# A change to a kernel

A Trainium2 kernel in raw Bass. Each change is traced through the code before it is run; then its result is given, and at the end why.

## The inputs

From the reference program:

~~~python
kernel_name = 'mk_hybrid_d2_jaxref_r8_86ac23'
~~~

The reference program's inputs, by name, type and shape:

~~~text
L0_attn_a_x: float32 [4, 512, 128]
L0_attn_a_Wq: float32 [1024, 128]
L0_attn_a_Wk: float32 [1024, 128]
L0_attn_a_Wv: float32 [1024, 128]
L0_attn_a_Wg: float32 [8, 128]
L0_attn_a_bg: float32 [8]
L0_attn_a_Wo: float32 [128, 1024]
L0_attn_a_qk_gain: float32 []
L0_attn_b_norm1_w: float32 [128]
L0_attn_b_norm2_w: float32 [128]
L0_attn_b_g_wq: float32 [128, 128]
L0_attn_b_g_kv_down: float32 [128, 32]
L0_attn_b_g_k_up: float32 [32, 32]
L0_attn_b_g_v_up: float32 [32, 32]
L0_attn_b_g_wo: float32 [128, 128]
L0_attn_b_l_wq: float32 [128, 128]
L0_attn_b_l_wk: float32 [128, 32]
L0_attn_b_l_wv: float32 [128, 32]
L0_attn_b_l_wo: float32 [128, 128]
L0_ffn_wqkv: float32 [2, 128, 1536]
L0_ffn_q_scale: float32 [2, 64]
L0_ffn_k_scale: float32 [2, 64]
L0_ffn_wo: float32 [2, 512, 128]
L0_ffn_ln_g: float32 [2, 128]
L0_ffn_ln_b: float32 [2, 128]
L0_ffn_w1: float32 [2, 128, 682]
L0_ffn_b1: float32 [2, 682]
L0_ffn_w2: float32 [2, 341, 128]
L0_ffn_b2: float32 [2, 128]
L1_attn_a_Wq: float32 [128, 128]
L1_attn_a_Wk: float32 [128, 128]
L1_attn_a_Wv: float32 [128, 128]
L1_attn_a_Wfc: float32 [128, 128]
L1_attn_b_ln_gamma: float32 [128]
L1_attn_b_ln_beta: float32 [128]
L1_attn_b_q_gamma: float32 [64]
L1_attn_b_k_gamma: float32 [64]
L1_attn_b_w_q: float32 [128, 128]
L1_attn_b_w_k: float32 [128, 128]
L1_attn_b_w_v: float32 [128, 128]
L1_attn_b_w_o: float32 [128, 128]
L1_attn_b_b_o: float32 [128]
L1_ffn_Ws: float32 [8, 128]
L1_ffn_bs: float32 [8]
L1_ffn_W1: float32 [8, 128, 128]
L1_ffn_b1: float32 [8, 128]
L1_ffn_W2: float32 [8, 128, 128]
L1_ffn_b2: float32 [8, 128]
~~~

## The kernel

This version passes the check below. Parts that the changes do not touch are left out, as marked.

~~~python
from contextlib import ExitStack
import numpy as np
import concourse.bass as bass
from concourse import mybir
STAGES = 8
ALU = mybir.AluOpType
ACT = mybir.ActivationFunctionType
F32 = mybir.dt.float32
U32 = mybir.dt.uint32
AX = mybir.AxisListType.X
P = 128
PAIR = 8
NP = 2
NB = 4
S = 512
NT = S // P
D = 128
HA, CH = 8, 64
HEADS = NB * HA
HF, DF = 8, 64
# ... lines 21 to 27 left out
HB = NG * NR
LW = 32
E = 8
TT = NB * NT
# ... lines 32 to 62 left out
    both = lambda a: np.concatenate([a, a], 1)
# ... lines 64 to 89 left out
def program(nc, x_in, w_in, c_in, r_in, out, scratch, c_at):
# ... lines 91 to 93 left out
    with ExitStack() as ctx:
        def sb(name, shape, dt=F32):
            return ctx.enter_context(nc.sbuf_tensor(name, shape, dt))
        Wt, Ct, Rt = sb("weights", [P, w_cols]), sb("consts", [P, c_cols]), sb("rows", [P, r_cols])
        def W(name, a=0, b=None):
            at, w = w_at[name]
            return Wt[:, at + a:at + (w if b is None else b)]
        def C(name, a=0, b=None):
            at, w = c_at[name]
            return Ct[:, at + a:at + (w if b is None else b)]
# ... lines 104 to 106 left out
        ident = C("ident")
        ps = ctx.enter_context(nc.psum_tensor("ps", [P, 8, 512], F32))
# ... lines 109 to 111 left out
        X = sb("X", [P, TT, D])
        XB = sb("XB", [P, 2 * NT, D])
        Y = sb("Y", [P, TT, D])
        stats = sb("stats", [P, TT, 6])
        mv = sb("mv", [P, TT, 2])
        rstd = sb("rstd", [P, 80])
        xT = sb("xT", [P, S])
        tabs = sb("tabs", [P, 2, 4, NT * DF])
        arena = sb("arena", [P, 24576])
        taken = [0]
        def carve(n):
            at = taken[0]
            taken[0] += n
            assert taken[0] <= 24576, taken
            return arena[:, at:at + n]
# ... lines 127 to 138 left out
        small = sb("small", [P, 6, 16])
# ... lines 140 to 159 left out
        g_ss = sb("g_ss", [P, 2, 16])
        g_small = sb("g_small", [P, 4, 8])
        g_mn, g_ri, g_rs = g_small[:, 0, :], g_small[:, 1, :], g_small[:, 2:4, :]
        g_rstd = sb("g_rstd", [P, 2, NT])
# ... lines 164 to 177 left out
        b_ri = sb("b_ri", [P, NR, NT, NG])
        b_ms, b_rs = sb("b_ms", [P, NT]), sb("b_rs", [P, 84])
# ... lines 180 to 187 left out
        c_w = carve(384)
        c_sums = sb("c_sums", [P, 2, HB])
        c_nm = sb("c_nm", [P, NT])
        taken[0] = 0
        m_xT, m_qT, m_kT = (carve(2 * 512).rearrange("p (z t) -> p z t", z=2) for _ in range(3))
        m_v = carve(2 * 512).rearrange("p (z j d) -> p z j d", z=2, j=NT)
        m_sq = carve(1024)
# ... lines 195 to 202 stand in the diff
        e_xT = carve(512)
        e_xs = carve(2048).rearrange("p (c t) -> p c t", c=NB)
        e_acc = carve(2048).rearrange("p (i d) -> p i d", i=TT)
        e_h = carve(1024).rearrange("p (z t) -> p z t", z=2)
        e_small = carve(6 * 128).rearrange("p (k i e) -> p k i e", k=6, i=TT)
        e_lg, e_ex, e_pr, e_oh, e_cand, e_pos = (e_small[:, k] for k in range(6))
        e_pre = carve((TT + 1) * E).rearrange("p (i e) -> p i e", e=E)
        e_m = carve(6 * 16).rearrange("p (k i) -> p k i", k=6)
        e_rstd, e_nm = (carve(TT) for _ in range(2))
        e_eo = carve(8)
        e_rt = sb("e_rt", [P, TT], U32)
        e_idx = sb("e_idx", [P, TT], U32)
        names = """lent0 lent1 lent2 lent3 ln_out pow_in pow_out dve_step act_step stage_end
            a_zero a_xT_ps a_xT a_gate_ps a_gate_in a_decay a_gsum a_spans a_gamma a_qk a_sq a_ss a_rn a_qn a_kn a_qt a_qT
            a_kt a_kT a_s a_st a_max a_exp a_raw a_sum a_p a_pt a_pT a_cross a_y a_add a_v a_vin a_wT_ps a_wT a_vo_ps a_vo
# ... lines 218 to 225 stand in the diff
        for stage in ("b_", "c_", "m_"):
            sems.update(zip([n for n in names if n[:2] == stage], [sems[n] for n in lent]))
        s = type("Sems", (), sems)
        batch_go = ctx.enter_context(nc.semaphore("batch_go"))
        batch_done = ctx.enter_context(nc.semaphore("batch_done"))
        batch_seen = ctx.enter_context(nc.semaphore("batch_seen"))
# ... lines 232 to 237 left out
        e_names = """e_b2_rows e_var e_root e_nm e_ln e_xT_ps e_xT_in e_lg_ps e_shift e_expd e_probs e_route e_xsT_ps e_xsT_in
            e_rank_ps e_rank_in e_idx_in e_up e_relu e_down e_acc_in e_tile e_kept e_sent
            e_b2_0 e_b2_1 e_b2_2 e_b2_3 e_back0 e_back1 e_back2 e_back3""".split()
# ... lines 241 to 243 left out
        g_names = """zero ln var root4 yt hin pq pk sqq sqk rk rq ss ka qa root qt kt qin kin s ttr exp pt pin
            v vin vx0 vx1 vx2 vx3 pv os ot oin out add sh h2 hnt hnin gate gin val gelu mid b2 down y dve_step pool_step""".split()
# ... lines 246 to 263 left out
        def need(eng, sem, n):
            if n > 0:
                eng.wait_ge(sem, n)
        @block.tensor
        def _(pe):
            mm, tr = pe.matmul, pe.transpose
            def transposes(bank, src):
                for j in range(NT):
                    last = tr(ps[:, bank, j * P:(j + 1) * P], src(j), ident)
                return last
            def linear_attention():
                def fold_weights(half):
                    for k in range(4):
                        h = 4 * half + k
                        last = tr(ps[:, 3, k * P:(k + 1) * P], W("a_qkv", 2048 + h * P, 2048 + (h + 1) * P), ident)
# ... lines 279 to 281 left out
                    for k in range(4):
                        h = 4 * half + k
                        last = mm(ps[:, 4, k * P:(k + 1) * P], a_wT[:, k, :], W("a_wo", h * P, (h + 1) * P),
# ... lines 285 to 290 left out
                def gates():
                    pe.wait_ge(s.a_xT, NB)
                    for i in range(TT):
                        last = mm(ps[:, 5, i * HA:(i + 1) * HA], a_xT[:, i // NT, i % NT * P:(i % NT + 1) * P], W("a_wg"),
                                  start=True, stop=True)
                    last.then_inc(s.a_gate_ps, 1)
                def decays():
                    pe.wait_ge(s.a_decay, 1)
                    for k, name in enumerate(("half0", "ones", "cross")):
                        last = mm(ps[:, 5, P * k + P:P * k + 2 * P], C(name), a_gate, start=True, stop=True)
                    last.then_inc(s.a_gsum, 1)
                def project_qk(n):
# ... lines 303 to 305 left out
                    both = W("a_qkv", 0, 2048).rearrange("p (c n) -> p c n", c=2)[:, :, h * P:(h + 1) * P]
# ... lines 307 to 353 left out
                def mix(n):
# ... lines 355 to 360 left out
                    for i in range(NT):
                        for j in range(i, NT):
                            last = mm(ps[:, 6, j * P:(j + 1) * P], a_mt[:, n % 2, i, (j - i) * P:(j - i + 1) * P],
                                      a_v[:, n % 4, i, :], start=h == i == j == 0, stop=h == HA - 1,
                                      skip_group_check=True)
# ... lines 366 to 394 left out
            def prepare(k, i):
# ... lines 396 to 406 left out
                elif i == 2 and glob:
                    pe.wait_ge(s.b_hT, k + 1)
                    need(pe, s.b_kT_in, k)
                    mm(ps[0:32, lo + 1, :], W("b_down"), xT[:, :], start=True, stop=True).then_inc(s.b_lat_ps, 1)
# ... lines 411 to 432 left out
            def windows(F):
                n0, m0 = TILES * F, GROUPS * F
                pe.wait_ge(gs.zero, F + 1)
                def scores(n, t):
# ... lines 437 to 442 left out
                    for i in range(4):
                        for hf in range(2):
                            rows = slice(64 * hf, 64 * hf + 64)
# ... lines 446 to 506 left out
                def turn_out(n):
                    N = n0 + n
                    pe.wait_ge(gs.os, N + 1)
                    pe.wait_ge(gs.vin, n0 + tiles_by(n + 3))
                    need(pe, gs.add, N)
                    for c in range(4):
                        last = tr(ps[:, 2, c * P:(c + 1) * P], g_os[:, c * P:(c + 1) * P], ident)
                    last.then_inc(gs.ot, 1)
# ... lines 515 to 586 left out
            def small_heads():
                unit = lambda U: (U // NR, U % NR, U < 16)
                def scores(U, j, gp):
# ... lines 590 to 596 left out
                    for hh in range(2):
                        rows = slice(64 * gp + 32 * hh, 64 * gp + 32 * hh + 32)
# ... lines 599 to 601 left out
                def values(U, j):
# ... lines 603 to 608 left out
                    for g in range(NG):
                        rows = slice(32 * g, 32 * g + 32)
# ... lines 611 to 642 left out
            def head_attention():
                def project(u):
# ... lines 645 to 648 left out
                    mm(ps[:, u % 2, 0:384], c_xT[:, z % 2, j * P:(j + 1) * P], c_w, start=True, stop=True)\
                        .then_inc(s.c_qkv, 1)
                def sum_products(u):
                    pe.wait_ge(s.c_prod, u + 1)
                    need(pe, s.c_shift, u - 1)
                    for d in range(HD):
                        last = mm(ps[:, 2 + u % 2, 0:256], ident, c_prod[:, u % 2, d, :], start=d == 0, stop=d == HD - 1)
# ... lines 656 to 660 left out
                def rows_out(z):
                    pe.wait_ge(s.c_os, NT * z + NT)
                    need(pe, s.c_oT, z)
                    transposes(5, lambda j: c_os[:, z % 2, j, :]).then_inc(s.c_oT_ps, 1)
                    pe.wait_ge(s.c_oT, z + 1)
                    need(pe, s.c_add, z)
                    for j in range(NT):
                        last = mm(ps[:, 6, j * P:(j + 1) * P], c_oT[:, j * P:(j + 1) * P], W("c_fc"),
                                  start=True, stop=True)
                    last.then_inc(s.c_out, 1)
                for t in range(-3, TT + 3):
# ... lines 672 to 678 left out
                    if t >= 6 and (t - 6) % NT == 0:
                        rows_out((t - 6) // NT)
            def full_attention():
                def turn_x(z):
                    pe.wait_ge(gs.ln, 5 * NB + z + 1)
                    need(pe, s.m_vin, z)
                    transposes(7, lambda j: Y[:, NT * z + j, :]).then_inc(s.m_xT_ps, 1)
                def project_qk(z):
                    pe.wait_ge(s.m_xT, z + 1)
                    need(pe, s.m_qT, z)
                    need(pe, s.m_kT, z)
                    for c in range(2):
                        for j in range(NT):
                            last = mm(ps[:, 5 + c, j * P:(j + 1) * P], m_xT[:, z % 2, j * P:(j + 1) * P],
                                      W("d_qkv", 128 * c, 128 * c + 128), start=True, stop=True)
                    last.then_inc(s.m_qk, 1)
                def project_v(z):
                    need(pe, s.m_vin, z)
                    for j in range(NT):
                        last = mm(ps[:, 7, j * P:(j + 1) * P], m_xT[:, z % 2, j * P:(j + 1) * P],
                                  W("d_qkv", 2 * P, 3 * P), start=True, stop=True)
                    last.then_inc(s.m_v, 1)
                def turn_qk(z):
                    pe.wait_ge(s.m_norm, z + 1)
                    transposes(5, lambda j: m_qn[:, j, :]).then_inc(s.m_tq, 1)
                    transposes(6, lambda j: m_kn[:, j, :]).then_inc(s.m_tk, 1)
                def scores(n):
                    z, i = n // NT, n % NT
                    pe.wait_ge(s.m_qT, z + 1)
                    pe.wait_ge(s.m_kT, z + 1)
                    need(pe, s.m_exp, n)
                    for h in range(2):
                        rows = slice(DF * h, DF * h + DF)
                        last = mm(ps[:, h, :], m_qT[rows, z % 2, i * P:(i + 1) * P], m_kT[rows, z % 2, :],
                                  start=True, stop=True)
                    last.then_inc(s.m_s, 1)
                def turn_probs(n):
                    pe.wait_ge(s.m_exp, n + 1)
                    need(pe, s.m_pT_a, n)
                    need(pe, s.m_pT_b, n)
                    for h in range(2):
                        for j in range(NT):
                            last = tr(ps[:, 2 + h, j * P:(j + 1) * P], m_p[:, n % 2, h, j * P:(j + 1) * P], ident)
                    last.then_inc(s.m_tp, 1)
                def values(n):
                    z = n // NT
                    pe.wait_ge(s.m_pT_a, n + 1)
# ... lines 726 to 752 stand in the diff
                        turn_x((t + 5) // NT)
                    if before_batch(t, 4):
                        project_qk((t + 4) // NT)
                    if before_batch(t, 2):
                        project_v((t + 2) // NT)
                    if rows_at(t - 1):
                        values(t - 1)
            def experts(k):
# ... lines 761 to 765 left out
                def logits(c):
# ... lines 767 to 770 left out
                    for j in range(NT):
                        last = mm(ps[:, 2, E * j:E * j + E], e_xT[:, j * P:(j + 1) * P], W("e_ws"), start=True, stop=True)
# ... lines 773 to 777 left out
                def ranks(c):
# ... lines 779 to 781 left out
                    mm(ps[:, 2, 64:96], C("before"), oh, start=True, stop=True)
                    mm(ps[:, 2, 96:128], C("ones"), oh, start=True, stop=True).then_inc(es.e_rank_ps, 1)
                def up(q):
# ... lines 785 to 788 left out
                    mm(ps[:, 4 + q % 2, :], W("e_w1", 128 * e, 128 * e + 128), e_xs[:, c, :],
                       start=True, stop=True).then_inc(es.e_up, 1)
                def down(q):
# ... lines 792 to 794 left out
                    for j in range(NT):
                        last = mm(ps[:, 6 + q % 2, j * P:(j + 1) * P], e_h[:, q % 2, j * P:(j + 1) * P],
                                  W("e_w2", 128 * e, 128 * e + 128), start=True, stop=True)
# ... lines 798 to 854 left out
        def _(act):
            steps_done = Count()
            after = chain(act, s.act_step, steps_done)
            copy = lambda o, i: act.activation(o, i, ACT.Copy)
            def linear_attention():
                def keep_x(z):
                    act.wait_ge(s.a_xT_ps, z + 1)
                    copy(a_xT[:, z, :], ps[:, 7 - z % 2, :]).then_inc(s.a_xT, 1)
# ... lines 863 to 872 left out
                def exps(n):
# ... lines 874 to 876 left out
                    for j in range(NT):
                        last = act.activation(a_e[:, j, :], a_sc[:, j, :], ACT.Exp, bias=nma[:, c + j:c + j + 1],
                                              scale=-1.0, accum_out=rsa[:, c + j:c + j + 1])
# ... lines 880 to 886 left out
                def fold_weights(half):
                    act.wait_ge(s.a_wT_ps, half + 1)
                    need(act, s.a_vo_ps, half)
                    copy(a_wT, ps[:, 3, :].rearrange("p (h d) -> p h d", h=4)).then_inc(s.a_wT, 1)
# ... lines 891 to 893 left out
                def keep_q(n):
                    act.wait_ge(s.a_qt, n + 1)
                    need(act, s.a_st, n - 1)
                    copy(a_qT[:, n % 2, :], ps[:, 2, :]).then_inc(s.a_qT, 1)
                def keep_k(n):
                    act.wait_ge(s.a_kt, n + 1)
                    need(act, s.a_st, n - 1)
                    copy(a_kT[:, n % 2, :], ps[:, 2, :]).then_inc(s.a_kT, 1)
                def squares(n):
                    act.wait_ge(s.a_qk, n + 1)
                    need(act, s.a_ss, n)
                    act.activation(a_sq[:, :, 0:P], ps[:, 0:2, :].rearrange("p b (i d) -> p (b i) d", d=P), ACT.Square,
                                   scale=float(P) ** -0.5)\
                        .then_inc(s.a_sq, 1)
                def keep_probs(n):
                    act.wait_ge(s.a_pt, n + 1)
                    need(act, s.a_y, n - 1)
                    copy(a_mt[:, n % 2, :, 0:P], ps[:, 2, :].rearrange("p (j t) -> p j t", j=NT)).then_inc(s.a_pT, 1)
                def keep_values(n):
                    act.wait_ge(s.a_v, n + 1)
                    need(act, s.a_y, n - 3)
                    copy(a_v[:, n % 4], ps[:, 7, :].rearrange("p (j d) -> p j d", j=NT)).then_inc(s.a_vin, 1)
# ... lines 916 to 940 left out
            def prepare(k, i):
# ... lines 942 to 946 left out
                elif i == 3 and glob:
# ... lines 948 to 950 left out
                    copy(b_latT[0:32, :], ps[0:32, lo + 1, :]).then_inc(s.b_lat_in, 1)
                elif i == 7:
                    act.wait_ge(s.b_ss, k + 1)
                    after(act.activation(b_rs[:, :], b_rs[:, :], ACT.Ln))
                    act.activation(b_rs[:, :], b_rs[:, :], ACT.Exp, scale=-0.5).then_inc(s.b_rn, 1)
                elif i == 13:
                    act.wait_ge(s.b_tps, k + 1)
                    copy(b_qT[:, k % 2], ps[:, lo, :]).then_inc(s.b_qT_in, 1)
            def windows(F):
# ... lines 960 to 967 left out
                def keep_values(n):
# ... lines 969 to 973 left out
                    copy(g_v[:, j, :], ps[:, 2, :]).then_inc(gs.vin, 1)
                def keep_qk(n):
# ... lines 976 to 978 left out
                    copy(g_qT, ps[:, 6, :].rearrange("p (c t) -> p c t", c=4)).then_inc(gs.qin, 1)
# ... lines 980 to 982 left out
                def keep_out(n):
# ... lines 984 to 986 left out
                    copy(g_oT, ps[:, 2, :].rearrange("p (c t) -> p c t", c=4)).then_inc(gs.oin, 1)
# ... lines 988 to 1002 left out
                def keep_h(g):
# ... lines 1004 to 1006 left out
                    copy(g_hT[64:128, g % 2, 1:S], ps[64:128, 3, 0:S - 1]).then_inc(gs.hin, 1)
                def keep_hn(g):
# ... lines 1009 to 1011 left out
                    act.activation(g_hnT, ps[:, 7, :], ACT.Identity, scale=W("f_cols", 8 * l, 8 * l + 1),
                                   bias=W("f_cols", 8 * l + 1, 8 * l + 2)).then_inc(gs.hnin, 1)
# ... lines 1014 to 1052 left out
            def small_heads():
                def finish(U, j):
                    k = (U - 5) // NR
                    if U % NR == 1 and 0 <= k < 2 * NB and j == 2:
                        act.wait_ge(s.b_oT_ps, k + 1)
                        copy(b_oT, ps[:, 7, :]).then_inc(s.b_oT_in, 1)
                for U in range(34):
                    k, glob = U // NR, U < 16
                    for j in range(NT):
                        if U < 32:
                            for gp in range(2):
# ... lines 1064 to 1068 left out
                                act.activation(b_p[:, U % 2, 2 * gp:2 * gp + 2, at:at + n], ps[:, b:b + 2, 0:n],
                                               ACT.Exp, scale=float(HD) ** -0.5).then_inc(s.b_exp, 1)
# ... lines 1071 to 1073 left out
            def head_attention():
                def norm_out(z):
                    act.wait_ge(s.c_nm, z + 1)
                    for j in range(NT):
                        last = act.activation(Y[:, NT * z + j, :], X[:, NT * z + j, :], ACT.Identity,
                                              scale=g_rstd[:, 0, j:j + 1], bias=c_nm[:, j:j + 1])
                    last.then_inc(gs.ln, 1)
                def keep_kv(u):
                    act.wait_ge(s.c_qkv, u + 1)
                    need(act, s.c_mix, u - 3)
                    copy(c_kv[:, u % 4, :], ps[:, u % 2, 128:384]).then_inc(s.c_kv, 1)
                def exps(u):
                    act.wait_ge(s.c_shift, u + 1)
                    act.activation(c_e[:, u % 2], c_e[:, u % 2], ACT.Exp, scale=float(HD) ** -0.5).then_inc(s.c_exp, 1)
                copy(c_w[:, 0:256].rearrange("p (b d h) -> p b d h", b=2, h=HB),
                     W("c_qkv", 0, 256).rearrange("p (b h d) -> p b d h", b=2, h=HB))
                copy(c_w[:, 256:384], W("c_qkv", 256, 384)).then_inc(s.c_w, 1)
                for t in range(-4, TT + 3):
                    z = (t + 4) // NT
                    if (t + 4) % NT == 0 and z < NB:
                        norm_out(z)
                    z = (t + 3) // NT
                    if (t + 3) % NT == 0 and 0 <= z < NB:
                        act.wait_ge(s.c_xT_ps, z + 1)
                        need(act, s.c_qkv, NT * (z - 1))
                        copy(c_xT[:, z % 2, :], ps[:, 4, :]).then_inc(s.c_xT, 1)
                    if 0 <= t + 1 < TT:
                        keep_kv(t + 1)
                    if t >= 6 and (t - 6) % NT == 0:
# ... lines 1103 to 1105 left out
                        copy(c_oT, ps[:, 5, :]).then_inc(s.c_oT, 1)
                    if 0 <= t - 1 < TT:
                        exps(t - 1)
            def full_attention():
                scale = float(DF) ** -0.5
                def keep_x(z):
                    act.wait_ge(s.m_xT_ps, z + 1)
                    need(act, s.m_v, z - 1)
                    act.activation(m_xT[:, z % 2, :], ps[:, 7, :], ACT.Identity, scale=W("d_cols", 0, 1),
                                   bias=W("d_cols", 1, 2)).then_inc(s.m_xT, 1)
                def squares(z):
                    act.wait_ge(s.m_qk, z + 1)
                    need(act, s.m_ss, z)
                    act.activation(m_sq.rearrange("p (b n) -> p b n", b=2), ps[:, 5:7, :], ACT.Square)\
                        .then_inc(s.m_sq, 1)
                def keep_values(z):
                    act.wait_ge(s.m_v, z + 1)
                    need(act, s.m_pv, NT * (z - 1))
                    copy(m_v[:, z % 2], ps[:, 7, :].rearrange("p (j d) -> p j d", j=NT)).then_inc(s.m_vin, 1)
                def keep_q(z):
                    act.wait_ge(s.m_tq, z + 1)
                    need(act, s.m_s, NT * (z - 1))
                    act.activation(m_qT[:, z % 2, :], ps[:, 5, :], ACT.Copy, scale=W("d_cols", 2, 3)).then_inc(s.m_qT, 1)
                def exps(n):
# ... lines 1130 to 1148 stand in the diff
                    if rows_at(t - 1):
                        keep_probs(t - 1)
                    if rows_at(t):
                        exps(t)
                    if before_batch(t, 1):
                        keep_q((t + 1) // NT)
                    if before_batch(t, 5):
# ... lines 1156 to 1160 left out
            def experts(k):
                b, n = NB * k, E * NB
                def norm(c):
                    act.wait_ge(es.e_nm, b + c + 1)
                    for i in range(NT * c, NT * c + NT):
                        last = act.activation(e_xl[:, i, :], X[:, i, :], ACT.Identity,
                                              scale=e_rstd[:, i:i + 1], bias=e_nm[:, i:i + 1])
                    last.then_inc(es.e_ln, 1)
                def keep_xT(c):
                    act.wait_ge(es.e_xT_ps, b + c + 1)
                    need(act, es.e_lg_ps, b + c)
                    copy(e_xT[:, :], ps[:, 0, :]).then_inc(es.e_xT_in, 1)
# ... lines 1173 to 1176 left out
                def keep_routed(c):
                    act.wait_ge(es.e_xsT_ps, b + c + 1)
                    copy(e_xs[:, c, :], ps[:, 1, :]).then_inc(es.e_xsT_in, 1)
# ... lines 1180 to 1187 left out
                for q in range(n):
# ... lines 1189 to 1192 left out
                    act.activation(e_h[:, q % 2, :], ps[:, 4 + q % 2, :], ACT.Relu, bias=W("e_b1", q % E, q % E + 1))\
# ... lines 1194 to 1242 left out
        def _(dve):
# ... lines 1244 to 1248 left out
            tt, ts, stt = dve.tensor_tensor, dve.tensor_scalar, dve.scalar_tensor_tensor
# ... lines 1250 to 1266 left out
            def wide(ap, shape, axis):
                return ap.unsqueeze(axis).broadcast_to(shape)
# ... lines 1269 to 1290 left out
            def linear_attention():
# ... lines 1292 to 1330 left out
                def normalise(n):
# ... lines 1332 to 1338 left out
                    tt(a_kn, view(1), wide(root[:, 1], [P, NT, P], 2), ALU.mult).then_inc(s.a_kn, 1)
# ... lines 1340 to 1362 left out
                def add_rows(z):
                    dve.wait_ge(s.a_y, HA * (z + 1))
                    tt(stream(z), stream(z), ps[:, 6, :].rearrange("p (j d) -> p j d", j=NT), ALU.add)\
                        .then_inc(s.a_add, 1)
# ... lines 1367 to 1403 left out
            def prepare(k, i):
# ... lines 1405 to 1424 left out
                elif i == 6:
# ... lines 1426 to 1428 left out
                    stt(ss, ss, 1.0 / HD, wide(b_ms[:, :], [P, NT, 20], 2), ALU.mult, ALU.add).then_inc(s.b_ss, 1)
# ... lines 1430 to 1455 left out
            def windows(F):
                n0, m0 = TILES * F, GROUPS * F
                heads = lambda t: t.rearrange("p (h d) -> p h d", h=HF)
                def norm_out(n):
                    N = n0 + n
                    dve.wait_ge(gs.pv, N + 1)
                    need(dve, gs.ot, N)
                    tt(heads(g_os), heads(ps[:, 3, :]), wide(g_ri, [P, HF, DF], 2), ALU.mult).then_inc(gs.os, 1)
# ... lines 1464 to 1474 left out
                def rope(src, low, tabs_at, l, j, done):
                    table = lambda i: wide(tabs[:, l, i, j * DF:(j + 1) * DF], [P, HF, DF], 1)
                    tt(heads(low[0]), heads(src), table(tabs_at), ALU.mult)
                    tt(heads(low[1]), heads(src), table(tabs_at + 1), ALU.mult).then_inc(done, 1)
# ... lines 1479 to 1567 left out
            def small_heads():
# ... lines 1569 to 1575 left out
                def finish(U, j):
# ... lines 1577 to 1581 left out
                    if j == 1 and 0 <= V < 32:
# ... lines 1583 to 1589 left out
                        tt(b_os[:, :, :, r, :], o[:, :, :, 0:HD], wide(b_ri[:, r], [P, NT, NG, HD], 3), ALU.mult)\
                            .then_inc(s.b_div, 1)
                    k = (U - 5) // NR
                    if U % NR == 1 and 0 <= k < 2 * NB and j == 3:
                        dve.wait_ge(s.b_out, k + 1)
                        to = stream(k) if k < NB else X[:, NT * (k - NB):NT * (k - NB) + NT, :]
# ... lines 1596 to 1608 left out
            def head_attention():
                heads = lambda ap: ap.rearrange("p (d h) -> p d h", h=HB)
                full = [P, HD, HB, HB]
                def products(u):
                    dve.wait_ge(s.c_kv, u + 1)
                    need(dve, s.c_s, u - 1)
                    tt(c_prod[:, u % 2].rearrange("p d (h t) -> p d h t", h=HB),
                       heads(ps[:, u % 2, 0:128]).unsqueeze(3).broadcast_to(full),
                       heads(c_kv[:, u % 4, 0:128]).unsqueeze(2).broadcast_to(full), ALU.mult).then_inc(s.c_prod, 1)
                def shift(u):
# ... lines 1619 to 1624 left out
                    tt(c_e[:, u % 2], sc, wide(mxa[:, :], [P, HB, HB], 2), ALU.subtract).then_inc(s.c_shift, 1)
# ... lines 1626 to 1631 left out
                def values(u):
# ... lines 1633 to 1639 left out
                    tt(c_os[:, z % 2, j, :].rearrange("p (h d) -> p h d", h=HB), red.rearrange("p (h d) -> p h d", h=HB),
                       wide(c_sums[:, u % 2, :], [P, HB, HD], 2), ALU.mult).then_inc(s.c_os, 1)
                for t in range(-6, TT + 4):
# ... lines 1643 to 1651 left out
                    if z < NB and r == 0:
                        dve.wait_ge(gs.ln, 4 * NB + z)
                        norm_stats(0, X[:, NT * z:NT * z + NT, :])
                        norm_var(0)
                    if z < NB and r == 1:
                        dve.wait_ge(gs.root4, rooted.n)
                        stt(c_nm[:, :], mv[:, 0:NT, 0], -1.0, g_rstd[:, 0, :], ALU.mult, ALU.mult).then_inc(s.c_nm, 1)
                    if t >= 7 and (t - 7) % NT == 0:
                        z = (t - 7) // NT
                        x = X[:, NT * z:NT * z + NT, :]
                        dve.wait_ge(s.c_out, z + 1)
                        tt(x, x, ps[:, 6, :].rearrange("p (j d) -> p j d", j=NT), ALU.add).then_inc(s.c_add, 1)
                dve.wait_ge(s.c_add, NB)
            def full_attention():
                scale = float(DF) ** -0.5
                stream = lambda z: X[:, NT * z:NT * z + NT, :]
                def sums(z):
                    dve.wait_ge(s.m_sq, z + 1)
                    need(dve, s.m_norm, z)
# ... lines 1671 to 1679 stand in the diff
                    ins.then_inc(s.m_norm, 1)
                def keep_k(z):
                    dve.wait_ge(s.m_tk, z + 1)
                    need(dve, s.m_s, NT * (z - 1))
                    ts(m_kT[:, z % 2, :], ps[:, 6, :], W("d_cols", 3, 4), None, ALU.mult).then_inc(s.m_kT, 1)
                def maxima(n):
                    c = 2 * (n % 2)
                    dve.wait_ge(s.m_s, n + 1)
                    need(dve, s.m_exp, n - 1)
                    after(dve.tensor_reduce(mxa[:, c:c + 2], ps[:, 0:2, :], AX, ALU.max))
                    ts(nma[:, c:c + 2], mxa[:, c:c + 2], -scale, None, ALU.mult).then_inc(s.m_max, 1)
                def keep_probs(n):
                    dve.wait_ge(s.m_tp, n + 1)
                    need(dve, s.m_pv, n - 1)
# ... lines 1694 to 1714 stand in the diff
                    if rows_at(t - 2):
                        add_rows(t - 2)
                    if rows_at(t - 1):
                        reciprocals(t - 1)
                        keep_probs(t - 1)
                    if before_batch(t, 9):
                        z = (t + 9) // NT
                        dve.wait_ge(back_sem[z], 16)
                        norm_stats(0, stream(z))
                        norm_var(0, True)
                    if before_batch(t, 8):
                        z = (t + 8) // NT
                        norm_apply(0, Y[:, NT * z:NT * z + NT, :], stream(z), gs.ln)
                    if before_batch(t, 3):
                        sums((t + 3) // NT)
                    if before_batch(t, 2):
# ... lines 1731 to 1738 stand in the diff
                def step(ins):
                    after(ins)
                def four(ap):
                    return ap.unsqueeze(2).broadcast_to([P, NT, E])
                def variance(c):
                    for i in range(NT * c, NT * c + NT):
                        last = dve.bn_stats(stats[:, i, :], X[:, i, :])
# ... lines 1746 to 1751 left out
                def centre(c):
                    at = slice(NT * c, NT * c + NT)
                    dve.wait_ge(es.e_root, b + c + 1)
                    stt(e_nm[:, at], mv[:, at, 0], -1.0, e_rstd[:, at], ALU.mult, ALU.mult).then_inc(es.e_nm, 1)
                def shift(c):
                    at = slice(NT * c, NT * c + NT)
                    dve.wait_ge(es.e_lg_ps, b + c + 1)
                    step(tt(e_lg[:, at, :], ps[:, 2, 0:32].rearrange("p (i e) -> p i e", i=NT),
                            wide(R("bs"), [P, NT, E], 1), ALU.add))
                    step(dve.tensor_reduce(e_m[:, 0, at], e_lg[:, at, :], AX, ALU.max))
                    tt(e_lg[:, at, :], e_lg[:, at, :], four(e_m[:, 0, at]), ALU.subtract).then_inc(es.e_shift, 1)
                def route(c):
                    at = slice(NT * c, NT * c + NT)
# ... lines 1765 to 1771 left out
                    step(tt(cand, cand, wide(C("iota8"), [P, NT, E], 1), ALU.mult))
                    step(dve.tensor_reduce(e_m[:, 4, at], cand, AX, ALU.min))
                    tt(oh, wide(C("iota8"), [P, NT, E], 1), four(e_m[:, 4, at]), ALU.is_equal)
# ... lines 1775 to 1784 left out
                def places_of_all():
# ... lines 1786 to 1788 left out
                    step(tt(e_pos, e_pos, wide(e_eo, [P, TT, E], 1), ALU.add))
# ... lines 1790 to 1792 left out
                def unit(q):
# ... lines 1794 to 1799 left out
                    for j in range(NT):
                        i = NT * c + j
                        ins = stt(e_acc[:, i, :], ps[:, 6 + q % 2, j * P:(j + 1) * P], e_oh[:, i, e:e + 1],
# ... lines 1803 to 1878 left out
        def _(pool):
# ... lines 1880 to 1882 left out
                pool.tensor_tensor(rstd[:, at:at + n], rstd[:, at:at + n], C("neghalf", 0, n), ALU.pow)\
# ... lines 1884 to 1887 left out
            def linear_attention():
                def root(z):
                    r = rstd[:, NT * z:NT * z + NT]
                    pool.wait_ge(gs.var, rooted.next())
                    pool.tensor_tensor(r, r, C("neghalf", 0, NT), ALU.pow).then_inc(gs.root4, 1)
# ... lines 1893 to 1904 left out
                def roots(n):
                    r = a_rn[:, n % 2, :]
                    pool.wait_ge(s.a_ss, n + 1)
                    pool.tensor_tensor(r, r, C("neghalf", 0, 8), ALU.pow).then_inc(s.a_rn, 1)
# ... lines 1909 to 1923 left out
                    pool.tensor_tensor(g_rstd[:, 0, :], g_rstd[:, 0, :], C("neghalf", 0, NT), ALU.pow)\
# ... lines 1925 to 1956 left out
            def windows(F):
                n0, m0 = TILES * F, GROUPS * F
                halves = lambda t: t.rearrange("p (h a d) -> p h a d", h=HF, a=2)
                heads = lambda t: t.rearrange("p (h d) -> p h d", h=HF)
                def root4(k):
                    pool.wait_ge(gs.var, rooted.next())
                    pool.tensor_tensor(g_rstd[:, k, :], g_rstd[:, k, :], C("neghalf", 0, NT), ALU.pow)\
# ... lines 1964 to 1973 left out
                def roots(n):
# ... lines 1975 to 1977 left out
                    stepped_after(pool.tensor_tensor(ss[:, 8:16], ss[:, 8:16], C("neghalf", 0, 8), ALU.pow))
                    pool.tensor_tensor(heads(g_kr), heads(g_kr),
                                       ss[:, 8:16].unsqueeze(2).broadcast_to([P, HF, DF]), ALU.mult).then_inc(gs.ka, 1)
                    pool.tensor_tensor(ss[:, 0:8], ss[:, 0:8], C("neghalf", 0, 8), ALU.pow).then_inc(gs.root, 1)
                def add_bias(g):
# ... lines 1983 to 1985 left out
                    x, y = X[:, NT * z:NT * z + NT, :], Y[:, NT * z:NT * z + NT, :]
# ... lines 1987 to 2014 left out
            def head_attention():
# ... lines 2016 to 2023 left out
                for t in range(-6, TT + 1):
# ... lines 2025 to 2027 left out
                    if z < NB and r == 0:
                        pool.wait_ge(gs.var, rooted.next())
                        pool.tensor_tensor(g_rstd[:, 0, :], g_rstd[:, 0, :], C("neghalf", 0, NT), ALU.pow)\
                            .then_inc(gs.root4, 1)
            def full_attention():
                for t in range(-9, TT):
                    if before_batch(t, 9):
                        pool.wait_ge(gs.var, rooted.next())
                        pool.tensor_tensor(g_rstd[:, 0, :], g_rstd[:, 0, :], C("neghalf", 0, NT), ALU.pow)\
                            .then_inc(gs.root4, 1)
                    if before_batch(t, 7):
                        z = (t + 7) // NT
                        x = X[:, NT * z:NT * z + NT, :]
                        pool.wait_ge(gs.ln, 5 * NB + z + 1)
                        pool.tensor_tensor(x, x, R("bo").unsqueeze(1).broadcast_to([P, NT, D]), ALU.add)\
# ... lines 2043 to 2049 stand in the diff
                    r = e_rstd[:, NT * c:NT * c + NT]
                    pool.wait_ge(es.e_var, NB * k + c + 1)
                    pool.tensor_tensor(r, r, C("neghalf", 0, NT), ALU.pow).then_inc(es.e_root, 1)
                pool.wait_ge(es.e_b2_rows, 16)
                for i in range(TT):
                    if i % NT == 0:
                        pool.wait_ge(es.e_route, NB * k + i // NT + 1)
# ... lines 2057 to 2061 left out
                for i in range(TT):
# ... lines 2063 to 2066 left out
                    pool.indirect_dma_start(rows[:, :], bass.IndirectOffsetOnAxis(ap=e_idx[:, i:i + 1], axis=0),
# ... lines 2068 to 2106 left out
        def _(sp):
            sp.dma_start(X[:, :, :], x_in.rearrange("b (t p) d -> p (b t) d", p=P)).then_inc(s_x, 16)
# ... lines 2109 to 2119 left out
            def keep(to):
                sp.dma_start(to, X[:, :, :]).then_inc(es.e_kept, 16)
            def back():
                sp.wait_ge(es.e_sent, 16 * TT)
                rows = scratch.rearrange("(i p) d -> p i d", p=P)
                for z in range(NB):
                    at = slice(NT * z, NT * z + NT)
                    sp.dma_start(X[:, at, :], rows[:, at, :]).then_inc(back_sem[z], 16)
# ... lines 2128 to 2208 left out
def rows_at(n):
    return 0 <= n < TT
def kernel(**inputs):
# ... lines 2212 to 2253 left out
    rows = {"bg": a["bg"], "gain": a["qk_gain"].reshape(1), "qs": f["q_scale"].reshape(-1),
# ... lines 2255 to 2267 left out
    scratch = nc.dram_tensor("sorted_rows", (NB * S, D), f32, kind="Internal").ap()
# ... lines 2269 to 2271 left out
~~~

## The check

Each version is built for the chip and then run in the instruction-level simulator with its race detector on. The run must end, and the outputs must be finite and agree with the reference within bounds. A version can fail by a data race, a semaphore race, a deadlock, NaN or inf, wrong values, a read of memory that it has not written, or a refusal by the build. The simulator fills memory that was never written with NaN and refuses most reads of bytes that still belong to an earlier tile.

## Change 1, to the kernel above

~~~diff
--- before.py
+++ after.py
@@ -195,8 +195,8 @@
         m_qn, m_kn = (carve(512).rearrange("p (j d) -> p j d", j=NT) for _ in range(2))
         m_p = carve(2 * 1024).rearrange("p (z h s) -> p z h s", z=2, h=2)
         m_pT = carve(2 * 1024).rearrange("p (z h j t) -> p z h j t", z=2, h=2, j=NT)
-        m_os, m_oT = carve(P), carve(P)
-        m_rs = sb("m_rs", [P, 2, 2])
+        m_oT = carve(P)
+        m_rs = sb("m_rs", [P, 3, 2])
         m_rn = sb("m_rn", [P, 16])
         taken[0] = 0
         e_xl = carve(2048).rearrange("p (i d) -> p i d", i=TT)
@@ -218,8 +218,8 @@
             b_zero b_xT_ps b_hT b_lat_ps b_lat_in b_kvq b_ss b_rn b_qn b_rt b_rope b_kr b_tps b_qT_in b_kT_in
             b_s b_exp b_mask_p b_mask_v b_pv b_o_in b_rT b_div b_oT_ps b_oT_in b_out b_add b_xy
             c_w c_nm c_xT_ps c_xT c_qkv c_kv c_prod c_s c_shift c_exp c_sum c_mix c_os c_oT_ps c_oT c_out c_add
-            m_ri m_os m_oT_ps m_oT m_xT_ps m_xT m_qk m_sq m_ss m_rn m_norm m_tq m_qT m_tk m_kT m_v m_vin m_xb
-            m_s m_max m_exp m_tp m_pT_a m_pT_b m_pv m_rows m_out""".split()
+            m_ri m_oT m_row0 m_row1 m_xT_ps m_xT m_qk m_sq m_ss m_rn m_norm m_tq m_qT m_tk m_kT m_v m_vin m_xb
+            m_s m_max m_exp m_tp m_pT_a m_pT_b m_pv m_half m_out""".split()
         own = [n for n in names if n[:2] not in ("b_", "c_", "m_")]
         sems = {n: ctx.enter_context(nc.semaphore(n)) for n in own}
         lent = [n for n in own if n[:2] == "a_" or n[:4] == "lent"]
@@ -726,27 +726,28 @@
                     pe.wait_ge(s.m_pT_b, n + 1)
                     pe.wait_ge(s.m_vin, z + 1)
                     need(pe, s.m_out, n)
-                    for h in range(2):
-                        for j in range(NT):
-                            last = mm(ps[:, 4, h * DF:(h + 1) * DF], m_pT[:, n % 2, h, j, :],
-                                      m_v[:, z % 2, j, h * DF:(h + 1) * DF], start=j == 0, stop=j == NT - 1)
+                    for j in range(NT):
+                        for h in range(2):
+                            last = mm(ps[h * DF:(h + 1) * DF, 4, 0:P], m_v[:, z % 2, j, h * DF:(h + 1) * DF],
+                                      m_pT[:, n % 2, h, j, :], start=j == 0, stop=j == NT - 1, skip_group_check=True)
                     last.then_inc(s.m_pv, 1)
-                def turn_out(n):
-                    pe.wait_ge(s.m_os, n + 1)
+                def rows_out(n, h):
+                    rows = slice(DF * h, DF * h + DF)
+                    pe.wait_ge(s.m_oT, n + 1)
                     need(pe, s.m_out, n)
-                    tr(ps[:, 4, P:2 * P], m_os, ident).then_inc(s.m_oT_ps, 1)
-                def rows_out(n):
-                    pe.wait_ge(s.m_oT, n + 1)
-                    mm(ps[:, 4, 2 * P:3 * P], m_oT, W("d_wo"), start=True, stop=True).then_inc(s.m_rows, 1)
+                    if h:
+                        pe.wait_ge(s.m_row0, n + 1)
+                    mm(ps[:, 4, P * (h + 1):P * (h + 2)], m_oT[rows, :], W("d_wo")[rows, :], start=True, stop=True)\
+                        .then_inc(s.m_row1 if h else s.m_row0, 1)
                 for t in range(-5, TT + 2):
                     if rows_at(t):
                         scores(t)
                     if rows_at(t - 2):
-                        turn_out(t - 2)
+                        rows_out(t - 2, 0)
                     if rows_at(t - 1):
                         turn_probs(t - 1)
                     if rows_at(t - 2):
-                        rows_out(t - 2)
+                        rows_out(t - 2, 1)
                     if before_batch(t, 1):
                         turn_qk((t + 1) // NT)
                     if before_batch(t, 5):
@@ -1130,19 +1131,19 @@
                     c = 2 * (n % 2)
                     act.wait_ge(s.m_max, n + 1)
                     need(act, s.m_tp, n - 1)
-                    need(act, s.m_os, n - 1)
+                    need(act, s.m_out, n - 2)
                     for h in range(2):
                         last = act.activation(m_p[:, n % 2, h, :], ps[:, h, :], ACT.Exp, bias=nma[:, c + h:c + h + 1],
-                                              scale=scale, accum_out=m_rs[:, n % 2, h:h + 1])
+                                              scale=scale, accum_out=m_rs[:, n % 3, h:h + 1])
                     last.then_inc(s.m_exp, 1)
                 def keep_probs(n):
                     act.wait_ge(s.m_tp, n + 1)
                     need(act, s.m_pv, n - 1)
                     copy(m_pT[:, n % 2, 0], ps[:, 2, :].rearrange("p (j t) -> p j t", j=NT)).then_inc(s.m_pT_a, 1)
                 def keep_out(n):
-                    act.wait_ge(s.m_oT_ps, n + 1)
-                    need(act, s.m_rows, n)
-                    copy(m_oT, ps[:, 4, P:2 * P]).then_inc(s.m_oT, 1)
+                    act.wait_ge(s.m_pv, n + 1)
+                    need(act, s.m_row1, n)
+                    copy(m_oT, ps[:, 4, 0:P]).then_inc(s.m_oT, 1)
                 for t in range(-5, TT + 2):
                     if rows_at(t - 2):
                         keep_out(t - 2)
@@ -1671,9 +1672,9 @@
                     after(dve.tensor_reduce(m_rn[:, :], m_sq.rearrange("p (n d) -> p n d", d=DF), AX, ALU.add))
                     ts(m_rn[:, :], m_rn[:, :], 1.0 / DF, 1e-16, ALU.mult, ALU.max).then_inc(s.m_ss, 1)
                 def normalise(z):
-                    dve.wait_ge(s.m_rn, z + 1)
                     need(dve, s.m_tk, z)
                     for c, dst in enumerate((m_qn, m_kn)):
+                        dve.wait_ge(s.m_rn, 2 * z + c + 1)
                         src = ps[:, 5 + c, :].rearrange("p (n d) -> p n d", d=DF)
                         ins = tt(dst.rearrange("p j (h d) -> p (j h) d", d=DF), src,
                                  wide(m_rn[:, 8 * c:8 * c + 8], [P, 8, DF], 2), ALU.mult)
@@ -1694,21 +1695,18 @@
                     dve.tensor_copy(m_pT[:, n % 2, 1], ps[:, 3, :].rearrange("p (j t) -> p j t", j=NT))\
                         .then_inc(s.m_pT_b, 1)
                 def reciprocals(n):
-                    r = m_rs[:, n % 2, :]
+                    r = m_rs[:, n % 3, :]
                     dve.wait_ge(s.m_exp, n + 1)
                     dve.reciprocal(r, r).then_inc(s.m_ri, 1)
-                def norm_out(n):
-                    dve.wait_ge(s.m_pv, n + 1)
+                def add_rows(n):
+                    x, r = X[:, n, :], m_rs[:, n % 3, :]
                     dve.wait_ge(s.m_ri, n + 1)
-                    need(dve, s.m_oT_ps, n)
-                    heads = lambda a: a.rearrange("p (h d) -> p h d", h=2)
-                    tt(heads(m_os), heads(ps[:, 4, 0:P]), wide(m_rs[:, n % 2, :], [P, 2, DF], 2), ALU.mult)\
-                        .then_inc(s.m_os, 1)
-                def add_rows(n):
-                    x = X[:, n, :]
-                    dve.wait_ge(s.m_rows, n + 1)
                     dve.wait_ge(s.m_xb, n // NT + 1)
-                    tt(x, x, ps[:, 4, 2 * P:3 * P], ALU.add).then_inc(s.m_out, 1)
+                    dve.wait_ge(s.m_row0, n + 1)
+                    stt(x, ps[:, 4, P:2 * P], r[:, 0:1], x, ALU.mult, ALU.add).then_inc(s.m_half, 1)
+                    dve.wait_ge(s.m_row1, n + 1)
+                    dve.wait_ge(s.m_half, n + 1)
+                    stt(x, ps[:, 4, 2 * P:3 * P], r[:, 1:2], x, ALU.mult, ALU.add).then_inc(s.m_out, 1)
                 for t in range(-9, TT + 2):
                     if rows_at(t):
                         maxima(t)
@@ -1731,8 +1729,6 @@
                         normalise((t + 2) // NT)
                     if before_batch(t, 1):
                         keep_k((t + 1) // NT)
-                    if rows_at(t - 1):
-                        norm_out(t - 1)
                 dve.wait_ge(s.m_out, TT)
             def experts(k):
                 b, n = NB * k, E * NB
@@ -2043,7 +2039,9 @@
                             .then_inc(s.m_xb, 1)
                     if before_batch(t, 3):
                         pool.wait_ge(s.m_ss, (t + 3) // NT + 1)
-                        pool.tensor_tensor(m_rn[:, :], m_rn[:, :], C("neghalf", 0, 16), ALU.pow).then_inc(s.m_rn, 1)
+                        for c in range(2):
+                            r = m_rn[:, 8 * c:8 * c + 8]
+                            pool.tensor_tensor(r, r, C("neghalf", 0, 8), ALU.pow).then_inc(s.m_rn, 1)
             def experts(k):
                 rows = out.rearrange("b t d -> (b t) d") if k else scratch
                 for c in range(NB):
~~~

### Trace

1. The diff, in order.
 - Carve: m_os goes, m_oT stays at 128 columns, and m_rs becomes [P,3,2].
 - Names: m_os, m_oT_ps and m_rows go; m_row0, m_row1 and m_half come.
 - PE: values(n) writes a transposed, unnormalised output to bank 4, columns 0:128. rows_out(n,h) writes bank 4, columns 128:256 for h=0 and 256:384 for h=1.
 - ACT: exps uses m_rs slot n%3 and waits on m_out. keep_out copies bank 4, columns 0:128, to m_oT.
 - DVE: normalise waits on m_rn twice. norm_out goes, and add_rows becomes two scalar_tensor_tensor operations.
 - Pool: the power over m_rn is split in two.

2. Names and space. Four names `m_ri m_os m_oT_ps m_oT` become four, `m_ri m_oT m_row0 m_row1`, and `m_rows` becomes `m_half`, so the zip onto `lent` keeps its length. This stage's carve of the arena takes 128 columns fewer, and m_rs grows by 8 bytes per partition. The printed users of the removed names are all removed or replaced in the diff.

3. values(n), shapes. lhsT is m_v[128 tokens, 64] and rhs is m_pT[128, 128], so the output is [64, 128] on partitions 0:64 for h=0 and 64:128 for h=1. Does h=1's start at j=0 wipe h=0's sum, now that the groups interleave? The Trainium skill's PSUM page says that a first matmul clears bits over the bank times the 32-partition quadrants it writes. Here those are quadrants 0-1 and 2-3, so the two groups are independent. The trip order is (j0,h0 start), (j0,h1 start), (j1,h0), and so on to (j3,h1 stop). Bits cleared under columns 128:384 do no harm, because those outputs are single matmuls with start=True.

4. The arithmetic. m_oT[d, token] holds head h on partitions 64h to 64h+63. rows_out contracts `m_oT[rows, :]` with `W("d_wo")[rows, :]`, K=64, both operands starting at the same partition. The result is [tokens, D] for each head. Scaling each head's product by r[:, h:h+1] per token and adding it to X equals the former normalisation followed by one product. The values agree.

5. Slots of m_rs. exps(n) writes slot n%3, last used by tile n-3. `need(act, s.m_out, n - 2)` means that add_rows(n-3) has finished. At n=3 it waits for m_out>=1, tile 0. At n=15 it waits for 13, tile 12. reciprocals(n) waits on m_exp, and add_rows waits on m_ri. The slots are safe. For m_p, the removed m_os wait guarded m_rs, while `need(act, s.m_tp, n - 1)` remains for the m_p slot.

6. The m_rn split. Pool increments twice per batch, and DVE waits for 2z+1 and then 2z+2: 1,2 for z=0 and 7,8 for z=3. GpSimd's queue is FIFO and both increments come from that engine. The first half [0:8] is final when count 2z+1 arrives, because Pool's second write covers [8:16] only. Could that count be met by something else? No other printed line increments m_rn. sums(z) still waits on m_norm before overwriting m_rn.

7. m_oT reuse. keep_out(n) waits for m_pv n+1, then for m_row1>=n, so both products of tile n-1 have finished reading m_oT. rows_out(n,0) waits for m_oT n+1. No read precedes its writer.

8. Progress at trip t=5. PE runs scores(5), rows_out(3,0), turn_probs(4), rows_out(3,1), values(4). rows_out(3,0) needs m_oT>=4, from keep_out(3), which ACT reaches first in its trip 5 and which needs m_pv>=4 from PE trip 4. values(4) needs m_out>=4, from add_rows(3), which needs m_row1>=4, issued earlier in the same PE trip. exps(5) needs m_out>=3, which is add_rows(2). No cycle appears.

9. Bank 4 across tiles. values(n) waits for m_out>=n, so DVE has finished both reads of tile n-1 and ACT's copy is long over. keep_out(n) reads after m_pv, and rows_out(n,0) writes after m_oT. These handoffs are serial.

10. Bank 4 inside one tile. The removed code was one chain: m_pv, m_os, m_oT_ps, m_oT, m_rows, m_out, with one accessor of the bank at a time. The new tail splits after m_row0. DVE does `dve.wait_ge(s.m_row0, n + 1)` and then reads `ps[:, 4, P:2 * P]`. PE does `pe.wait_ge(s.m_row0, n + 1)` and then writes `ps[:, 4, P * (h + 1):P * (h + 2)]` with h=1, which is columns 256:384 of the same bank on all 128 partitions. Does any line order the two?
 - rows_out(n,1) also waits on m_oT n+1 and m_out>=n, both already met by rows_out(n,0).
 - m_half is incremented by the DVE read, but only DVE waits on it; PE never does.
 - m_row1 orders only the second DVE read after the PE write.
So the first read and the second product are unordered.

11. Do disjoint columns save it? The PSUM page counts collisions by bank and quadrant: TensorE writing while VectorE reads raised the error on every run, disjoint columns included. The m_row0 wait keeps the two row tiles, partitions 0:64 and 64:128, from writing the bank together, but it does nothing for DVE.

12. Timing. In a middle trip, turn_probs(t-1) stands between the two products and may hide the overlap. DVE may also reach add_rows late, after maxima(t). On the last trip, t=17, scores(17) and turn_probs(16) fail rows_at, so PE goes from rows_out(15,0) straight to rows_out(15,1). Both engines are then released by the same m_row0=16, provided DVE is already waiting there, as it has no maxima left. Overlap is likely there, and the missing order exists for every n.

13. Operands of the new scalar_tensor_tensor: one PSUM tensor, a [P,1] SBUF scalar and an SBUF tensor, with SBUF output. That is within the rule of one PSUM input for VectorE. The second operation waits on m_half before rereading x, so the read-after-write on X is covered; the first waits on m_xb for Pool's bias.

14. Weighing. Values, slots, counts and progress hold. The one fault is the PE write of bank 4 columns 256:384 against the DVE read of columns 128:256, unordered in every tile. The forecast is a PSUM bank conflict reported as a data race; the remaining doubt is whether the detector treats disjoint columns of a bank as conflicting.

Verdict before the run: it fails with a data race (chance of passing: 24 in 100).

### Result

The version failed with a data race.

~~~text
PsumBankConflict: PSUM bank conflict (core 0): DVE READ(ps) and the earlier PE WRITE(ps) both use PSUM bank 4, partitions 0-31, and nothing orders them: the earlier instruction is PE instruction #7283 and engine DVE is only synchronized with PE instructions through #7274.
Prior Instruction I-11242 :  PE Matmult wait:S[lent2]>=1 out=[dt.float32@ps_set+2304:[[4096, 128], [1, 128]]] in=[dt.float32@weights_set+923406:[[14242, 64], [1, 128]], dt.float32@arena_set+1583104:[[24576, 64], [1, 128]]] start_tensor_calc=True stop_tensor_calc=True tile_size=(64, 128) tile_position=(64, 0)  update:S[lent3]++1
Current Instruction I-22161 : DVE TensorScalarPtr wait:S[lent2]>=1 out=[dt.float32@X_set:[[2048, 128], [1, 128]]] in=[dt.float32@ps_set+2176:[[4096, 128], [1, 128]], dt.float32@m_rs_set:[[6, 128], [1, 1]], dt.float32@X_set:[[2048, 128], [1, 128]]] op0=AluOpType.mult reverse0=False op1=AluOpType.add reverse1=False apply_transpose=False is_tensor_scalar_addr=False is_scalar_tensor_tensor=True is_tensor_tensor_scan=False negate_second_output=False  update:S[a_max]++1
~~~

## Trying a fix

Step 10 found this. PE #7283 is the product on row tile (64, 0), writing bank 4 from column 256; DVE reads column 128 onward. Both wait only for `lent2`, which is `m_row0`. The second product must wait for that read, which `m_half` already counts.

~~~diff
--- before.py
+++ after.py
@@ -737,5 +737,5 @@
                     need(pe, s.m_out, n)
                     if h:
-                        pe.wait_ge(s.m_row0, n + 1)
+                        pe.wait_ge(s.m_half, n + 1)
                     mm(ps[:, 4, P * (h + 1):P * (h + 2)], m_oT[rows, :], W("d_wo")[rows, :], start=True, stop=True)\
                         .then_inc(s.m_row1 if h else s.m_row0, 1)
~~~

`m_half` at n+1 comes after the DVE read, which itself follows `m_row0`, so the second product is ordered after that read and after the first row tile. The new risk is a deadlock: `add_rows(t-2)`, up to its `m_half` increment, must not need later PE work. In DVE trip t it follows only `maxima(t)`, fed by `scores(t)` earlier in the PE trip. Counts stay at one per tile. A hidden later fault remains possible, but the other handoffs of bank 4 are serial. Chance of passing: 91 in 100.

The patched version passed the check.

The run confirms that `m_half` supplies the missing order and that no deadlock follows; the patched version was not run on a chip. It cures the fault and gives up the overlap of the second product with the first read; PE's later instructions in the trip now stand behind that read too. Two words are too strong. "Both wait only for `lent2`": PE also waits for `m_oT` and `m_out`, DVE for `m_ri` and `m_xb`. "must": the first read could wait for `m_row1` instead.

## Why change 1 failed

The deciding rule is in the Trainium skill's PSUM page: two engines may not be in one bank and quadrant at once, even in disjoint columns. Before the change, `m_rows` was counted by the tile's last write to bank 4, so no PE write of the tile was left when DVE read in `add_rows`. On a chip an actual overlap would raise PSUM_COLLISION and mostly give wrong reads, by that page.

The trace in hindsight. The trace's forecast was right, and steps 10 and 11 decided it. Step 12's choice of the last trip as the likely place of an overlap is a guess about timing; the check needs only a missing order. The failing run settles step 14's doubt: disjoint columns of one bank do count as a conflict. The patched version passed with only that order added, which fits the trace's finding of a single fault.

To carry over. When a serial chain through one PSUM bank is split so that accesses by two engines, such as a VectorE read and a TensorE write, can both start from the same semaphore, look for a wait ordering that pair by bank and quadrant; disjoint columns do not order or separate them.
